# A change to a kernel

A Trainium2 kernel in raw Bass. Each change is traced through the code before it is run; then its result is given, and at the end why.

## The inputs

From the reference program:

~~~python
kernel_name = 'mk_adj_resnorm_d2_adj_r2_647af6'
_drawn_inputs = setup_inputs
def setup_inputs(seed: int=0):
    np.random.seed(seed)
    _w = jnp.asarray
    def _rec_inputs():
        import jax
        import jax.numpy as jnp
        _gk = jax.random.key(seed)
        x = -0.000929 + 1 * jax.random.normal(jax.random.fold_in(_gk, 1), (4096, 128), jnp.float32)
        _a = jax.random.bernoulli(jax.random.fold_in(_gk, 2), 0.00390625, (4096, 4096))
        adj = _a.astype(jnp.int32)
        return (x, adj)
    x, adj = _rec_inputs()
    def _L0_gnn_setup():
        import jax, jax.numpy as jnp
        import numpy as np
        from jax import lax
        N = 4096
        D = 128
        CHUNK = 128
        key = jax.random.key(seed)
        k1, k2 = jax.random.split(key)
        x = jax.random.normal(k1, (N, D), dtype=jnp.float32)
        adj = jax.random.randint(k2, (N, N), 0, 2, dtype=jnp.int32)
        return {'x': x, 'adj': adj}
    _L0_gnn_all = _L0_gnn_setup()
    _L0_gnn_in = {k: v for k, v in _L0_gnn_all.items() if k in ()}
    del _L0_gnn_all
    def _L1_gnn_setup():
        import jax, jax.numpy as jnp
        import numpy as np
        N = 4096
        IN = 128
        OUT = 128
        THR = 0.0001
        ALPHA = 0.2
        NEG = -1000000000.0
        key = jax.random.key(seed)
        k1, k2, k3, k4 = jax.random.split(key, 4)
        inp = jax.random.normal(k1, (N, IN), jnp.float32)
        W = jax.random.normal(k2, (IN, OUT), jnp.float32) * (1.414 * np.sqrt(2.0 / (IN + OUT)))
        a = jax.random.normal(k3, (2 * OUT, 1), jnp.float32) * (1.414 * np.sqrt(2.0 / (2 * OUT + 1)))
        adj = jax.random.randint(k4, (N, N), 0, 2, jnp.int32)
        return {'input': inp, 'W': W, 'a': a, 'adj': adj, 'M': N}
    _L1_gnn_all = _L1_gnn_setup()
    _L1_gnn_in = {k: v for k, v in _L1_gnn_all.items() if k in ('W', 'a')}
    del _L1_gnn_all
    return {'x': x, 'adj': adj, 'L1_gnn_W': _L1_gnn_in['W'], 'L1_gnn_a': _L1_gnn_in['a']}
def setup_inputs(seed=0):
    import zlib
    import numpy as np
    out = dict(_drawn_inputs(seed))
    spreads = {}
    factors = {}
    for name, (base, spread) in spreads.items():
        noise = np.random.default_rng([zlib.crc32(name.encode()), seed]).standard_normal(out[name].shape)
        drawn = base * np.exp(spread * noise) if base else spread * noise
        out[name] = jnp.asarray(drawn.astype(out[name].dtype))
    for name, factor in factors.items():
        out[name] = (out[name] * factor).astype(out[name].dtype)
    return out
~~~

## The kernel

This version passes the check below. Parts that the changes do not touch are left out, as marked.

~~~python
from contextlib import ExitStack
import concourse.bass as bass
import concourse.mybir as mybir
ALU = mybir.AluOpType
ACT = mybir.ActivationFunctionType
AX = mybir.AxisListType
F32, BF16, I32, U32 = mybir.dt.float32, mybir.dt.bfloat16, mybir.dt.int32, mybir.dt.uint32
FP8 = mybir.dt.float8e4
P = 128
N = 4096
D = 128
TILES = N // P
# ... lines 13 to 15 left out
SEG = 128
SEGS = N // SEG
PAIRS = SEGS // 2
NONE = SEG - 1
QUARTERS = 4
QUARTER = SEGS // QUARTERS
QPAIRS = QUARTER // 2
PARTS = [(0, 6), (6, 12), (12, 18), (18, 24), (24, 28), (28, 32)]
# ... lines 24 to 45 left out
EXTRA = 10
SLOTS = DIRECT + EXTRA
ABSENT = -(2.0 ** 64)
# ... lines 49 to 87 left out
        self.eng, self.sem, self.per, self.base, self.k = eng, sem, per, turn * per, 0
    def __call__(self, instruction, passed=None):
# ... lines 90 to 98 left out
        self.eng, self.sem, self.n = eng, sem, 0
# ... lines 100 to 105 left out
def build(nc, x, adj, W, a, out, adjT, x1_all, h_all, d_all, v_all):
    with ExitStack() as ctx:
# ... lines 108 to 111 left out
        def sem(name):
            return ctx.enter_context(nc.semaphore(name))
        ident = sb("ident", [P, P])
        ones = sb("ones", [P, P])
        before = sb("before", [P, P])
# ... lines 117 to 123 left out
        code_row = sb("code_row", [P, SEGS, CODES], BF16)
# ... lines 125 to 134 left out
        seg16 = sb("seg16", [P, SEGS, BLOCKS])
# ... lines 136 to 139 left out
        adj_in = sb("adj_in", [P, QUARTERS, GT, QUARTER * SEG], BF16)
        at_home = sb("at_home", [P, SEGS * ROWS // 4 + SEGS * (D + 2)])
        hot = sb("hot", [P, 4, ROWS], BF16)
        x_split = sb("x_split", [P, 3, SEGS, D], BF16)
        acc = sb("acc", [P, 2, ROWS])
        accm = sb("accm", [P, 2, ROWS])
        codes = sb("codes", [P, GT, SEGS, CODES])
        keys2 = sb("keys2", [P, 2, SEGS * BLOCKS])
# ... lines 148 to 180 left out
        h_seg = sb("h_seg", [P, SEGS, HPAD])
# ... lines 182 to 188 left out
        r_col = sb("r_col", [P, SEGS])
# ... lines 190 to 200 left out
        base = sb("base", [P, 2])
        exact_at = sb("exact_at", [P, 4])
        exact_idx = sb("exact_idx", [P, QUARTERS + 2], U32)
        rf_col = sb("rf_col", [P, SEGS])
# ... lines 205 to 212 left out
        at = at_home[:, 0:SEGS * ROWS // 4].bitcast(FP8).rearrange("p (s i) -> p s i", i=ROWS)
        at_flat = at_home[:, 0:SEGS * ROWS // 2]
        at_end = SEGS * ROWS // 4
        codes2 = at_home[:, at_end:at_end + GT * SEGS * CODES].rearrange("p (t s c) -> p t s c", t=GT, s=SEGS)
        codes_of = [codes2, codes]
        h_f = at_home[:, at_end:at_end + SEGS * (D + 2)].rearrange("p (s c) -> p s c", s=SEGS)
        adj_flat = adj_in[:, :, :, :].rearrange("p q t n -> p (q t n)").bitcast(F32)
# ... lines 220 to 243 left out
        G_flat = G[:, :, :].rearrange("p k d -> p (k d)")
        h_flat = h_seg[:, :, :].rearrange("p s c -> p (s c)")[:, 0:N]
        d_chunks = [G_flat, h_flat]
        h_rows = h_flat.rearrange("p (t d) -> p t d", d=D)
        d_acc, d_max, d_x, h_own = y[:, 0, :], y[:, 1, :], y[:, 2, :], y[:, 3, :]
        d_y0, d_x1, d_x1T, d_hsum = own[:, 0, :], own[:, 1, :], own[:, 2, :], own[:, 3, :]
        d_u, d_upos, d_uneg, d_uexp = (gmax[:, t, :] for t in range(GT))
        d_wT = [CT[:, 0:P], CT[:, P:2 * P]]
        d_h = sb("d_h", [P, 3])
        d_hh = x1w[:, 0, :]
        d_stats, d_mv, d_std, d_rstd = stats[:, 0, :], mv[:, 0, :], std[:, 0:1], rstd[:, 0:1]
        d_s = sb("d_s", [P, 16])
        cnt, d_has, mx, nmx, zs, d_rz, topa, d_gate, sgn = (d_s[:, i:i + 1] for i in range(9))
        s_all = sb("s_all", [P, TILES])
        psR = ps("psR", [P, 2, 512])
        psS = ps("psS", [P, 2, 1024])
        psC = ps("psC", [P, 512])
        psA = ps("psA", [P, 512])
        psT = psS[:, :, 512:1024]
        turn_home = psA[:, :].bitcast(BF16).rearrange("p (s i) -> p s i", s=2)
        code_home = psC[:, 0:GT * QUARTER * CODES].rearrange("p (t s c) -> p t s c", t=GT, s=QUARTER)
        ex_turn_home = [bank.bitcast(BF16).rearrange("p (s e) -> p s e", e=P)
                        for bank in (psA[:, :], psC[:, :], psR[:, 1, :], psT[:, 1, :])]
# ... lines 267 to 277 stand in the diff
        split_mid = sem("split_mid")
        split_rest2 = sem("split_rest2")
        split_low = sem("split_low")
        adj_loaded = [sem(f"adj_loaded{b}") for b in range(QUARTERS)]
        turned = sem("turned")
        at_ready = sem("at_ready")
        at_stored = [sem(f"at_stored{k}") for k in range(QUARTERS)]
        direct_read = sem("direct_read")
        ranked = sem("ranked")
        hot_ready = sem("hot_ready")
        filled = [sem(f"filled{b}") for b in range(2)]
        free = [sem(f"free{b}") for b in range(2)]
        coded = sem("coded")
        codes_copied = sem("codes_copied")
        codes_read = sem("codes_read")
        hot_used = sem("hot_used")
        dve_step = sem("dve_step")
        list_ready = sem("list_ready")
        extra_known = sem("extra_known")
        placed = sem("placed")
        gathered = sem("gathered")
        extra_gathered = sem("extra_gathered")
        extra_ready = sem("extra_ready")
# ... lines 301 to 333 left out
        ex_loaded = [sem(f"ex_loaded{c}") for c in range(QUARTERS)]
# ... lines 335 to 388 left out
        adj_g = adj.bitcast(U32).rearrange("(g t p) n -> g p t n", t=GT, p=P)
        adj_q = adj.bitcast(U32).rearrange("n (q c) -> (n q) c", q=QUARTERS)
# ... lines 391 to 400 left out
        xs = h_seg[:, :, :].rearrange("p s c -> p (s c)")[:, 0:SEGS * D].rearrange("p (s d) -> p s d", d=D)
        def wait_fill(eng, use):
            i = FILL[use]
            eng.wait_ge(filled[i % 2], i // 2 + 1)
            return i % 2
        def regions(use):
            i = FILL[use]
            if i >= TAIL_START:
                return psS[:, 0, 0:ROWS], psS[:, 1, 0:ROWS]
            return psS[:, i % 2, 0:ROWS], psS[:, i % 2, ROWS:2 * ROWS]
        def wait_taken(eng, what, g):
            i = FILL[what, g, 0]
            eng.wait_ge(free[i % 2], i // 2 + 1)
        block = ctx.enter_context(nc.Block())
        @block.sync
        def _(sp):
            def store_quarter(g, k):
                sp.wait_ge(at_ready, g * PAIRS + (k + 1) * QPAIRS)
                sp.dma_start(adjT[g][:, k * QUARTER:(k + 1) * QUARTER, :], at[:, k * QUARTER:(k + 1) * QUARTER, :]
                             ).then_inc(at_stored[k], 16)
            def load_own(g):
                if g:
                    sp.wait_ge(own_used, g)
                sp.dma_start(own[:, :, :], x_g[g]).then_inc(own_loaded, 16)
            def store_x1(g):
# ... lines 426 to 439 stand in the diff
                sp.dma_start(a3[:, 2:3], a[0:D, :]).then_inc(weights_loaded, 16)
            load_own(0)
            for g in range(GROUPS):
                for k in range(QUARTERS):
                    store_quarter(g, k)
                    if k == 0 and g >= 3:
                        store_x1(g - 3)
                    if k == 3 and g >= 2:
                        load_own(g - 1)
            def load_at(i):
                g, k = ORDER[i]
                s0, s1 = PARTS[k]
                if i < RING:
                    for q in range(i * PART // QUARTER, min(((i + 1) * PART - 1) // QUARTER, QUARTERS - 1) + 1):
                        sp.wait_ge(coded, (GROUPS - 1) * QUARTERS + q + 1)
                        sp.wait_ge(at_stored[q], 16 * GROUPS)
                else:
                    sp.wait_ge(w_ready, i - RING + 1)
                sp.dma_start(at_ring[i % RING][:, 0:s1 - s0, :], adjT[g][:, s0:s1, :]).then_inc(at_loaded[i % RING], 16)
            def load_x1(g):
                if g >= 2:
                    sp.wait_ge(x1_used, g - 1)
# ... lines 462 to 502 left out
                    sp.sem_inc(sp_passed, 1)
                sp.dma_start(d_rows, d_all.rearrange("n c -> (n c)").partition_broadcast(P)).then_inc(d_rows_loaded, 16)
                sp.dma_start(v_rows, v_all.rearrange("n c -> (n c)").partition_broadcast(P)).then_inc(d_rows_loaded, 16)
                sp.dma_start(h_rows, h_all.rearrange("(t p) d -> p t d", p=P)).then_inc(d_rows_loaded, 16)
                with sp.Fori(0, TILES) as t:
                    sp.dma_start(d_adj, adj_t[t]).then_inc(e_tile_loaded, 16)
                    sp.dma_start(d_x, x1_t[t]).then_inc(e_tile_loaded, 16)
                    sp.dma_start(h_own, h_t[t]).then_inc(e_tile_loaded, 16)
                    sp.wait_ge(e_y_ready, t + 1)
                    sp.dma_start(out_t[t], d_x1).then_inc(e_out_stored, 16)
                    sp.wait_ge(e_out_stored, 16 * (t + 1))
                    sp.sem_inc(sp_passed, 1)
            sp.wait_ge(ex_stored, 16)
            sp.wait_ge(flag_ready, 1)
            with sp.If(sp.value_load(flag_int[0:1, 0:1], min_val=0, max_val=1) > 0):
                dense()
        @block.gpsimd
        def _(pool):
            def load_adj(g, k):
                if g >= GROUPS:
                    return
                if g:
                    pool.wait_ge(turned, (g - 1) * PAIRS + (k + 1) * QPAIRS)
# ... lines 526 to 532 stand in the diff
                      allow_small_or_imprecise_dtypes=True).then_inc(consts_pool, 1)
            pool.iota(code_val[:, :], [[-BLOCK, BLOCKS - 1]], base=0, channel_multiplier=1,
                      allow_small_or_imprecise_dtypes=True).then_inc(consts_pool, 1)
            pool.iota(block_id[:, :], [[1, BLOCKS]], base=0, channel_multiplier=0,
                      allow_small_or_imprecise_dtypes=True).then_inc(consts_pool, 1)
            pool.iota(seg16[:, :, :], [[16, SEGS], [0, BLOCKS]], base=0, channel_multiplier=0,
                      allow_small_or_imprecise_dtypes=True).then_inc(consts_pool, 1)
            pool.iota(place_iota[:, :], [[1, P]], base=1 - P, channel_multiplier=0,
# ... lines 541 to 551 stand in the diff
                pool.memset(G[:, 0:DIRECT * GT, :], ABSENT).then_inc(blanked, 1)
            def blank_extra(g):
                if g:
                    pool.wait_ge(extra_ready, g)
                pool.memset(G[:, DIRECT * GT:DIRECT * GT + EXTRA, :], ABSENT).then_inc(blanked, 1)
            def gather_direct(g, tiles):
                pool.wait_ge(list_ready, g + 1)
                pool.wait_ge(blanked, 2 * g + 1)
                for t in tiles:
                    for k in range(DIRECT):
                        pool.indirect_dma_start(
                            out=G[:, k * GT + t, :], out_offset=None, in_=x,
                            in_offset=bass.IndirectOffsetOnAxis(ap=idx[:, t, k:k + 1], axis=0),
                            bounds_check=N - 1, oob_is_err=False).then_inc(gathered, 16)
            def gather_extra(g, ks):
                wait_taken(pool, "index", g + 1)
                pool.wait_ge(blanked, 2 * g + 2)
                for k in ks:
                    pool.indirect_dma_start(
                        out=G[:, DIRECT * GT + k, :], out_offset=None, in_=x,
                        in_offset=bass.IndirectOffsetOnAxis(ap=idx_extra[:, k:k + 1], axis=0),
                        bounds_check=N - 1, oob_is_err=False).then_inc(extra_gathered, 16)
            for g in range(GROUPS + 1):
                load_adj(g + 1, 0)
                load_adj(g + 1, 1)
# ... lines 577 to 579 left out
                load_adj(g + 1, 2)
# ... lines 581 to 583 left out
                load_adj(g + 1, 3)
# ... lines 585 to 587 left out
            for c in range(QUARTERS):
                pool.indirect_dma_start(
                    out=ex_adj[:, c * QUARTER * SEG:(c + 1) * QUARTER * SEG], out_offset=None,
                    in_=adj_q, in_offset=bass.IndirectOffsetOnAxis(ap=exact_idx[:, c:c + 1], axis=0)).then_inc(ex_loaded[c], 16)
            pool.wait_ge(ex_listed, 2)
            pool.wait_ge(x1_stored, 16 * GROUPS)
            pool.indirect_dma_start(
                out=ex_x1, out_offset=None, in_=x1_all,
                in_offset=bass.IndirectOffsetOnAxis(ap=exact_idx[:, QUARTERS:QUARTERS + 1], axis=0)).then_inc(ex_rows, 16)
            pool.wait_ge(ex_out_ready, 1)
            pool.wait_ge(out_stored[0], 16 * (GROUPS // 2))
            pool.wait_ge(out_stored[1], 16 * (GROUPS // 2))
            pool.indirect_dma_start(
                out=out, out_offset=bass.IndirectOffsetOnAxis(ap=exact_idx[:, QUARTERS + 1:QUARTERS + 2], axis=0),
                in_=ex_out, in_offset=None, bounds_check=N - 1, oob_is_err=False).then_inc(ex_stored, 16)
            pool.wait_ge(ex_stored, 16)
        @block.scalar
        def _(act):
            def copy_turned_weights():
                b = wait_fill(act, ("turned_weights", 0, 0))
                nc.scalar.copy(wT[:, :], psS[:, b, 0:P]).then_inc(free[b], 1)
            def copy_weight_sums():
                b = wait_fill(act, ("weight_sums", 0, 0))
# ... lines 611 to 616 stand in the diff
                    act.wait_ge(split_rest2, k + 1)
                nc.scalar.copy(x_split[:, i, s0:s1, :], xs[:, s0:s1, :]).then_inc((split_high, split_mid, split_low)[i], 1)
            def evict(p):
                if p >= GROUPS * PAIRS:
                    return
                g, u = p // PAIRS, p % PAIRS
                act.wait_ge(turned, p + 1)
                if g and u % QPAIRS == 0:
                    act.wait_ge(coded, (g - 1) * QUARTERS + u // QPAIRS + 1)
                    act.wait_ge(at_stored[u // QPAIRS], 16 * g)
                nc.scalar.copy(at[:, 2 * u:2 * u + 2, :], turn_home, saturate=True).then_inc(at_ready, 1)
            def heat(g, s):
                n = g * SEGS + s
                act.wait_ge(ranked, n + 1)
                if n >= 4:
                    act.wait_ge(hot_used, n - 3)
                nc.scalar.activation(hot[:, n % 4, :], psR[:, n % 2, :], ACT.Relu, bias=is_none[:, :]).then_inc(hot_ready, 1)
            def copy_codes(q):
                g, k = q // QUARTERS, q % QUARTERS
                act.wait_ge(coded, q + 1)
                if g >= 2 and k == 0:
                    act.wait_ge(codes_read, g - 1)
                nc.scalar.copy(codes_of[g % 2][:, :, k * QUARTER:(k + 1) * QUARTER, :].rearrange("p t s c -> p t (s c)"),
                               psC[:, 0:GT * QUARTER * CODES].rearrange("p (t c) -> p t c", t=GT)).then_inc(codes_copied, 1)
            def copy_turns(g):
                b = wait_fill(act, ("turns", g, 0))
                places, rows = regions(("turns", g, 0))
                if g - 2 < GROUPS:
                    last = nc.scalar.copy(CT[:, :], places)
                if g - 3 >= 0:
                    last = nc.scalar.copy(x1T[:, (g - 3) * ROWS:(g - 2) * ROWS], rows)
                last.then_inc(free[b], 1)
            def deviation(g):
                act.wait_ge(var_ready, g + 1)
                nc.scalar.sqrt(std[:, :], mv[:, :, 1]).then_inc(std_ready, 1)
            def save_heads(g):
                b = wait_fill(act, ("heads", g + 3, 0))
                for i, bank in enumerate(regions(("heads", g + 3, 0))):
# ... lines 655 to 667 stand in the diff
                wait_taken(act, "heads", GROUPS - 1 + n)
                nc.scalar.activation(r_col[:, s0:s1], h_seg[:, s0:s1, DCOL], ACT.Exp, bias=cols[:, 0:1], scale=1.0 - ALPHA
                                     ).then_inc(cols_ready, 1)
                nc.scalar.activation(h_f[:, s0:s1, ZCOL], h_seg[:, s0:s1, DCOL], ACT.Exp, bias=cols[:, 1:2], scale=ALPHA
                                     ).then_inc(cols_ready, 1)
                nc.scalar.activation(h_f[:, s0:s1, TCOL], h_seg[:, s0:s1, DCOL], ACT.Exp, bias=cols[:, 2:3],
                                     scale=ALPHA - STEEP).then_inc(cols_ready, 1)
            def spread_rho(g):
                if g < BEGUN:
                    b = wait_fill(act, ("spread", g, 0))
                    from_ps, done = regions(("spread", g, 0))[0], free[b]
                else:
                    act.wait_ge(s_spread, g - BEGUN + 1)
                    act.wait_ge(relu_ready, SEGS_DONE[AT[g - 3, NPARTS - 1]])
                    from_ps, done = psS[:, 0, 0:ROWS], rho_ready
                nc.scalar.activation(rho[g % 3], from_ps, ACT.Exp, bias=cols[:, 3:4], scale=1.0 - ALPHA).then_inc(done, 1)
            def relu_part(i):
                g, k = ORDER[i]
                s0, s1 = PARTS[k]
                home = wbuf[i % WEIGHTS_AHEAD]
                if i >= WEIGHTS_AHEAD:
                    act.wait_ge(w_used, i - WEIGHTS_AHEAD + 1)
                elif i == 0:
                    act.wait_ge(turned, GROUPS * PAIRS)
                elif i == 2:
                    wait_fill(act, ("select", GROUPS - 1, PAIRS - 1))
                if k == 0:
                    if g < BEGUN:
                        wait_taken(act, "spread", g)
                    else:
                        act.wait_ge(rho_ready, g - BEGUN + 1)
                if g == 0:
                    act.wait_ge(cols_ready, 3 * max(1, k - 1))
                for s in range(s0, s1):
                    nc.scalar.activation(home[:, s - s0, :], rho[g % 3], ACT.Relu, bias=minus1[:, :],
                                         scale=r_col[:, s:s + 1]).then_inc(relu_ready, 1)
            for g in range(GROUPS):
# ... lines 705 to 714 stand in the diff
                        copy_weight_sums()
                    if g * PAIRS + u and u % QPAIRS == 0:
                        copy_codes((g * PAIRS + u) // QPAIRS - 1)
                    if g >= 3 and u == 1:
                        deviation(g - 3)
                    if g >= 2 and u == 3:
                        copy_turns(g)
                    if g >= 3 and u == 5:
                        save_heads(g - 3)
                    if g == GROUPS - 1 and u == 11:
                        act.wait_ge(shift_ready, 1)
                        scales(0)
                        spread_rho(0)
                    if g == GROUPS - 1 and u == 13:
                        spread_rho(1)
                    evict(g * PAIRS + u + 2)
            copy_codes(GROUPS * QUARTERS - 1)
            deviation(GROUPS - 3)
            def logs(g):
                act.wait_ge(zt_ready, g + 1)
                nc.scalar.activation(lnzt[:, :, :], zt[:, :, :], ACT.Ln, bias=zero1[:, :]).then_inc(lnzt_ready, 1)
            def uexp(g):
# ... lines 737 to 778 left out
            for c in range(1, QUARTERS):
                for s in range(c * QUARTER, (c + 1) * QUARTER):
# ... lines 781 to 795 left out
                    nc.scalar.copy(s_all[:, bass.ds(t, 1)], psR[:, 0, SCOL:SCOL + 1])
                    nc.scalar.copy(d_h[:, 0:1], psR[:, 0, DCOL:DCOL + 1])
                    nc.scalar.activation(sgn, psR[:, 0, VCOL:VCOL + 1], ACT.Sign).then_inc(act_step, 1)
                    act.wait_ge(act_step, t + 1)
                    nc.scalar.square(d_h[:, 1:2], sgn).then_inc(d_h_saved, 1)
                with act.Fori(0, TILES) as t:
                    act.wait_ge(e_logits_ready, t + 1)
                    nc.scalar.activation(d_p, d_z, ACT.Exp, bias=nmx, accum_out=zs).then_inc(e_exp_ready, 1)
                    for c in range(TILES):
                        act.wait_ge(e_turned, TILES * t + c + 1)
                        nc.scalar.copy(d_wT[c % 2], psT[:, 0, 0:P]).then_inc(e_turn_copied, 1)
                    act.wait_ge(e_neg_ready, t + 1)
                    nc.scalar.activation(d_uexp, d_uneg, ACT.Exp).then_inc(e_uexp_ready, 1)
                    act.wait_ge(e_var_ready, t + 1)
                    nc.scalar.sqrt(d_std, d_mv[:, 1:2]).then_inc(e_std_ready, 1)
            act.wait_ge(ex_stored, 16)
            act.wait_ge(flag_ready, 1)
            with act.If(act.value_load(flag_int[0:1, 0:1], min_val=0, max_val=1) > 0):
                dense()
        @block.tensor
        def _(pe):
            def turn(p):
                if p >= GROUPS * PAIRS:
# ... lines 819 to 827 stand in the diff
                for i in range(2):
                    at_col = (2 * u + i - k * QUARTER) * SEG
                    for t in range(GT):
                        mm = nc.tensor.transpose(turn_home[:, i, t * P:(t + 1) * P], adj_in[:, k, t, at_col:at_col + SEG],
                                                 ident_bf[:, :])
                mm.then_inc(turned, 1)
            def rank(n):
                if n >= GROUPS * SEGS:
                    return
                pe.wait_ge(at_ready, n // 2 + 1)
                if n >= 2:
                    pe.wait_ge(hot_ready, n - 1)
                nc.tensor.matmul(psR[:, n % 2, :], first[:, :], at[:, n % SEGS, :], start=True, stop=True
                                 ).then_inc(ranked, 1)
            def claim(use):
                i = FILL[use]
                if i >= 2:
                    pe.wait_ge(free[i % 2], i // 2)
                if i >= TAIL_START:
                    pe.wait_ge(free[(i - 1) % 2], (i - 1) // 2 + 1)
                return i % 2
            def select(g, s):
                n = g * SEGS + s
                i = FILL["select", g, s // 2]
                b = claim(("select", g, s // 2)) if s % 2 == 0 else i % 2
                if n < SEGS and s % QUARTER == 0:
                    pe.wait_ge(split_low, s // QUARTER + 1)
# ... lines 855 to 860 left out
            def code(g, s):
                n = g * SEGS + s
                q, j = n // QUARTER, n % QUARTER
                if j == 0:
                    if q:
                        pe.wait_ge(codes_copied, q)
                    nc.tensor.matmul(psC[:, 0:GT * QUARTER * CODES], two_ones[0:2, :],
                                     code_row[0:2, s:s + QUARTER, :].rearrange("p s c -> p (s c)").unsqueeze(1)
                                     .to_broadcast([2, GT, QUARTER * CODES]), start=True, stop=False, skip_group_check=True)
# ... lines 870 to 876 left out
                if j == QUARTER - 1:
# ... lines 878 to 975 left out
            for g in range(GROUPS):
                for u in range(PAIRS):
                    n = g * SEGS + 2 * u
# ... lines 979 to 1003 left out
            def weigh(i):
                g, k = ORDER[i]
                s0, s1 = PARTS[k]
                home = wbuf[i % WEIGHTS_AHEAD]
                if k == 0:
                    if g == 0:
                        pe.wait_ge(hot_ready, GROUPS * SEGS)
# ... lines 1011 to 1013 left out
                    elif g == 2:
                        pe.wait_ge(codes_copied, GROUPS * QUARTERS)
# ... lines 1016 to 1021 left out
                for s in range(s0, s1):
                    for t in range(GT):
                        at_col = t % 2 * HPAD
                        mm = nc.tensor.matmul(sums_home[g % 3][t // 2][:, at_col:at_col + D + 2],
                                              home[:, s - s0, t * P:(t + 1) * P], h_f[:, s, :],
                                              start=(s == 0 and t % 2 == 0), stop=(s == SEGS - 1), skip_group_check=True)
# ... lines 1028 to 1087 left out
            def ex_turn(c):
                pe.wait_ge(ex_loaded[c], 16)
                for s in range(QUARTER):
                    mm = nc.tensor.transpose(ex_turn_home[c][:, s, :], ex_adj[:, (c * QUARTER + s) * SEG:
                                                                            (c * QUARTER + s + 1) * SEG], ident_bf[:, :])
                mm.then_inc(ex_turned, 1)
            def ex_weigh(c):
                pe.wait_ge(ex_w_ready, c + 1)
                for s in range(c * QUARTER, (c + 1) * QUARTER):
                    mm = nc.tensor.matmul(psR[:, 0, 0:D], ex_rise[:, s, :], h_seg[:, s, 0:D], start=(s == 0),
                                          stop=(s == SEGS - 1))
                if c == QUARTERS - 1:
# ... lines 1100 to 1113 left out
                    nc.tensor.transpose(psT[:, 0, 0:P], d_x1, ident[:, :]).then_inc(d_x1_turned, 1)
                    pe.wait_ge(d_x1T_copied, t + 1)
                    nc.tensor.matmul(psR[:, 0, 0:HCOLS], d_x1T, w_aug[:, :], start=True, stop=True
                                     ).then_inc(d_h_ready, 1)
                pe.wait_ge(d_rows_loaded, 48)
                pe.sem_inc(e_turn_copied, 1)
                with pe.Fori(0, TILES) as t:
                    pe.wait_ge(e_weights_ready, t + 1)
                    for c in range(TILES):
                        pe.wait_ge(e_turn_copied, TILES * t + c + 1)
                        nc.tensor.transpose(psT[:, 0, 0:P], d_p[:, c * P:(c + 1) * P], ident[:, :]
                                            ).then_inc(e_turned, 1)
                        pe.wait_ge(e_turn_copied, TILES * t + c + 2)
                        mm = nc.tensor.matmul(psR[:, 0, 0:D], d_wT[c % 2], h_rows[:, c, :],
                                              start=(c == 0), stop=(c == TILES - 1))
                    mm.then_inc(e_sum_ready, 1)
            pe.wait_ge(ex_stored, 16)
            pe.wait_ge(flag_ready, 1)
            with pe.If(pe.value_load(flag_int[0:1, 0:1], min_val=0, max_val=1) > 0):
                dense()
        @block.vector
        def _(dve):
# ... lines 1136 to 1142 stand in the diff
            V.memset(minus1[:, :], -1.0)
            V.memset(zero1[:, :], 0.0)
            V.memset(w_aug[:, D:D + 2], 0.0)
            V.memset(base[:, :], 0.0)
            V.memset(suspect[:, :], 0.0)
            V.memset(has_extra[:, :], 0.0)
            V.memset(code_row[:, :, :], 0.0)
            V.memset(code_base[:, COUNT:PICKS], 1.0)
            V.memset(code_base[:, PICKS:CODES], 0.0)
            dve.wait_ge(consts_pool, 7)
            V.tensor_scalar(ident[:, :], before[:, :], 0.0, None, ALU.is_equal).then_inc(consts_dve, 1)
            V.tensor_scalar(is_none[:, :], part_id[:, :], float(NONE), None, ALU.is_equal)
            V.tensor_scalar(is_row[:, 0:1], part_id[:, :], 0.0, None, ALU.is_equal)
            V.tensor_scalar(is_row[:, 1:2], part_id[:, :], 1.0, None, ALU.is_equal)
            V.tensor_scalar(is_source[:, :], part_id[:, :], float(NONE), None, ALU.is_lt).then_inc(consts_dve, 1)
            dve.wait_ge(consts_dve, 5)
            V.tensor_scalar(before[:, :], before[:, :], 0.0, None, ALU.is_lt).then_inc(consts_dve, 1)
            dve.wait_ge(consts_dve, 6)
            V.tensor_copy(ident_bf[:, :], ident[:, :])
            V.tensor_copy(before_bf[:, :], before[:, :])
            V.tensor_tensor(first[:, 0:NONE], ident[:, 0:NONE], before[:, 0:NONE], ALU.subtract)
            V.tensor_scalar(first[:, NONE:P], before[:, NONE:P], -1.0, None, ALU.mult).then_inc(consts_dve, 1)
# ... lines 1165 to 1169 left out
            after(m2)
            m4 = mark(V.tensor_tensor(code_in[:, :], code_in[:, :], code_int[:, :].bitcast(F32), ALU.mult))
            after(m4)
            V.tensor_scalar(code_base[:, 0:BLOCKS - 1], code_in[:, :], is_source[:, :], None, ALU.mult)
            m = mark(V.tensor_scalar(code_base[:, BLOCKS - 1:BLOCKS], code_in[:, BLOCKS - 2:BLOCKS - 1], is_none[:, :], None,
                                     ALU.mult))
            m6 = mark(V.tensor_scalar(block_id[:, :], block_id[:, :], is_row[:, 1:2], None, ALU.mult))
            after(m6)
            V.scalar_tensor_tensor(out=code_row[:, :, 0:BLOCKS], in0=seg16[:, :, :], scalar=is_row[:, 0:1],
                                   in1=block_id[:, :].unsqueeze(1).to_broadcast([P, SEGS, BLOCKS]),
                                   op0=ALU.mult, op1=ALU.add)
            after(m)
            m = mark(V.tensor_copy(codebook[:, :], code_base[:, :]))
            after(m)
            m = mark(V.memset(code_base[:, COUNT:COUNT + 1], 0.0))
            m = mark(V.memset(code_base[:, BLOCKS - 1:BLOCKS], 0.0))
            after(m)
            V.memset(taken_book[:, PICKS:CODES], -1.0)
            V.tensor_scalar(taken_book[:, 0:PICKS], code_base[:, 0:PICKS], is_source[:, :], -1.0, ALU.mult, ALU.mult
                            ).then_inc(consts_dve, 1)
            def split_off(k, i):
                s0, s1 = k * QUARTER, (k + 1) * QUARTER
# ... lines 1192 to 1198 stand in the diff
            merge_mark = [0]
            last_max = [None]
            def best(g, u):
                b = wait_fill(dve, ("select", g, u))
                if u == 0:
                    if g:
                        after(merge_mark[0])
                    V.tensor_copy(acc_flat, psS[:, b, :]).then_inc(free[b], 1)
                else:
                    dve.wait_ge(free[last_max[0][0]], last_max[0][1])
                    V.tensor_tensor(acc_flat, acc_flat, psS[:, b, :], ALU.max).then_inc(free[b], 1)
                last_max[0] = (b, FILL["select", g, u] // 2 + 1)
            def join(g):
                dve.wait_ge(free[last_max[0][0]], last_max[0][1])
                if g >= 2:
                    i = FILL["index", g, 0]
                    dve.wait_ge(filled[i % 2], i // 2 + 1)
                merge_mark[0] = mark(V.tensor_tensor(accm[:, g % 2, :], acc[:, 0, :], acc[:, 1, :], ALU.max))
            top_mark = {}
            def count(g):
                dve.wait_ge(codes_copied, (g + 1) * QUARTERS)
                tiles = slice(g * GT, (g + 1) * GT)
# ... lines 1221 to 1234 left out
            def decode(g, half):
                after(top_mark[GT - 1] if half == 0 else half_mark[0])
# ... lines 1237 to 1243 left out
                if half == 0:
# ... lines 1245 to 1255 left out
                    half_mark[0] = mark(V.tensor_scalar(code_at[:, :, :], seg_of[:, :, :], float(16 * BLOCK - SEG),
# ... lines 1257 to 1317 left out
            def direct_max(g, half):
                if half == 0:
# ... lines 1320 to 1330 left out
            def extra_rows(g):
                dve.wait_ge(extra_gathered, 16 * EXTRA * (g + 1))
                at0 = DIRECT * GT
                half = EXTRA // 2
                a = mark(V.tensor_tensor(G[:, at0:at0 + half, :], G[:, at0:at0 + half, :], G[:, at0 + half:at0 + 2 * half, :],
# ... lines 1336 to 1393 left out
                a = mark(V.tensor_reduce(ext3[:, 1:2], h_seg[:, :, DCOL], AX.X, ALU.min))
                V.tensor_reduce(ext3[:, 2:3], h_seg[:, :, SCOL], AX.X, ALU.max)
                after(a)
                a = mark(V.tensor_scalar(ext3[:, 1:2], ext3[:, 1:2], -1.0, None, ALU.mult))
                after(a)
                V.tensor_tensor(spread3[:, :, :], ident[:, :].unsqueeze(1).to_broadcast([P, 3, P]),
                                ext3[:, :].unsqueeze(2).to_broadcast([P, 3, P]), ALU.mult).then_inc(lim_ready, 1)
            def take_ranges():
                b = wait_fill(dve, ("range", 0, 0))
                V.tensor_reduce(lim[:, :], regions(("range", 0, 0))[1][:, 0:3 * P].rearrange("p (k c) -> p k c", c=P), AX.X,
                                ALU.max).then_inc(free[b], 1)
                wait_taken(dve, "range", 0)
                V.tensor_tensor(chk[:, 0:1], lim[:, 0:1], lim[:, 1:2], ALU.add)
                V.tensor_tensor(chk[:, 1:2], lim[:, 0:1], lim[:, 2:3], ALU.add)
                mark(V.tensor_tensor(chk[:, 11:12], lim[:, 0:1], shift[:, :], ALU.subtract))
            def row_columns():
                V.tensor_scalar(h_seg[:, :, ROW_COL], row_id[:, :], -1.0, float(N), ALU.mult, ALU.add)
                V.tensor_tensor(rf_col[:, :], r_col[:, :], h_f[:, :, ZCOL], ALU.mult).then_inc(ex_cols_ready, 1)
            def scale_part(k):
                s0, s1 = PARTS[k]
                dve.wait_ge(cols_ready, 3 * max(1, k - 1))
                V.tensor_tensor(h_f[:, s0:s1, 0:D], h_seg[:, s0:s1, 0:D],
# ... lines 1416 to 1423 stand in the diff
                            count(g - 1)
                            if g >= 2:
                                make_lists(g - 2, 2)
                        if u == 1 and g >= 3:
                            normalise(g - 3)
                        if u in (2, 3) and g >= 2:
                            direct_max(g - 2, u - 2)
                        if 4 <= u < 8:
                            top_keys(g - 1, u - 4)
                        if u in (8, 9):
                            decode(g - 1, u - 8)
                        if u in (10, 11):
                            make_lists(g - 1, u - 10)
                        if u == 12 and g >= 2:
                            extra_rows(g - 2)
                        if u == 13 and g >= 2:
                            take_route(g - 2)
                        if u == 13:
                            place_extras(g - 1)
                        if u == 14 and g >= 2:
                            aggregate(g - 2)
                        if u == 14:
# ... lines 1446 to 1624 left out
            a = mark(V.tensor_scalar(exact_at[:, 0:1], info[:, ROW_COL:ROW_COL + 1], 1.0, -float(QUARTERS), ALU.max, ALU.mult))
# ... lines 1626 to 1628 left out
            V.tensor_scalar(exact_idx[:, QUARTERS + 1:QUARTERS + 2], info[:, ROW_COL:ROW_COL + 1], -1.0, float(N), ALU.mult,
                            ALU.add)
            after(a)
            V.tensor_scalar(exact_idx[:, 0:QUARTERS], place_iota[:, P - QUARTERS:P], exact_at[:, 0:1],
                            float(QUARTERS * N + QUARTERS - 1), ALU.add, ALU.add).then_inc(ex_listed, 1)
            after(c)
            V.tensor_scalar(exact_idx[:, QUARTERS:QUARTERS + 1], exact_at[:, 1:2], float(N), None, ALU.add
# ... lines 1636 to 1646 left out
            def of_sources(cols_of, c):
                return cols_of[:, c * QUARTER:(c + 1) * QUARTER].unsqueeze(2).to_broadcast([P, QUARTER, P])
            def of_rows(row):
                return row.unsqueeze(1).to_broadcast([P, QUARTER, P])
            def quarter(home, c):
                return home[:, c * QUARTER:(c + 1) * QUARTER, :]
# ... lines 1653 to 1715 left out
            V.tensor_scalar(junk[:, :, :].rearrange("p t c -> p (t c)")[:, 0:SEGS], h_seg[:, :, VCOL], 0.0, 0.0,
# ... lines 1717 to 1725 left out
            V.tensor_scalar(flag_cols[:, 1:2], chk[:, 2:3], float(TILES * SEGS), None, ALU.add)
# ... lines 1727 to 1739 left out
            def dense_max(t):
                step = Steps(dve, d_max_step, DENSE_MAX_STEPS, t)
                dve.wait_ge(d_tile_loaded, 32 * (t + 1))
                V.tensor_scalar(d_bias, d_adj, 0.0, ABSENT, ALU.is_equal, ALU.mult)
                V.memset(d_acc, ABSENT)
# ... lines 1745 to 1813 left out
def kernel(**inputs):
# ... lines 1815 to 1825 left out
    args.append(nc.dram_tensor("adjT_dram", (GROUPS, P, SEGS, ROWS), _mybir.dt.float8e4, kind="Internal").ap())
    for name, cols in ("x1_dram", D), ("h_dram", D), ("d_dram", 1), ("v_dram", 1):
        args.append(nc.dram_tensor(name, (N, cols), _mybir.dt.float32, kind="Internal").ap())
# ... lines 1829 to 1831 left out
~~~

## The check

Each version is built for the chip and then run in the instruction-level simulator with its race detector on. The run must end, and the outputs must be finite and agree with the reference within bounds. A version can fail by a data race, a semaphore race, a deadlock, NaN or inf, wrong values, a read of memory that it has not written, or a refusal by the build. The simulator fills memory that was never written with NaN and refuses most reads of bytes that still belong to an earlier tile.

## Change 1, to the kernel above

~~~diff
--- before.py
+++ after.py
@@ -267,11 +267,11 @@
         sums_home = [[psR[:, 0, :], psR[:, 1, :]], [psT[:, 0, :], psT[:, 1, :]], [psA[:, :], psC[:, :]]]
         consts_pool = sem("consts_pool")
         consts_dve = sem("consts_dve")
-        adj_first = sem("adj_first")
+        adj_first = [sem(f"adj_first{k}") for k in range(QUARTERS)]
         weights_loaded = sem("weights_loaded")
         w_aug_ready = sem("w_aug_ready")
-        x_blank = sem("x_blank")
-        x_loaded = [sem("x_first"), sem("x_loaded")]
+        x_blank = [sem("x_blank_first"), sem("x_blank_rest")]
+        x_loaded = [sem(f"x_loaded{k}") for k in range(QUARTERS)]
         blanked = sem("blanked")
         split_high = sem("split_high")
         split_rest = sem("split_rest")
@@ -426,14 +426,19 @@
                 sp.wait_ge(x1_ready, g + 1)
                 sp.dma_start(x1_g[g], x1w[:, :, :]).then_inc(x1_stored, 16)
             x_s = x.rearrange("(s p) d -> p s d", p=SEG)
-            def load_x(i, s0, s1):
-                sp.dma_start(xs[0:96, s0:s1, :], x_s[0:96, s0:s1]).then_inc(x_loaded[i], 16)
-                sp.wait_ge(x_blank, i + 1)
-                sp.dma_start(xs[96:112, s0:s1, :], x_s[96:112, s0:s1]).then_inc(x_loaded[i], 16)
-                sp.dma_start(xs[112:NONE, s0:s1, :], x_s[112:NONE, s0:s1]).then_inc(x_loaded[i], 16)
-            load_x(0, 0, QUARTER)
-            sp.wait_ge(adj_first, 16)
-            load_x(1, QUARTER, SEGS)
+            def load_x(k):
+                s0, s1 = k * QUARTER, (k + 1) * QUARTER
+                sp.dma_start(xs[0:96, s0:s1, :], x_s[0:96, s0:s1]).then_inc(x_loaded[k], 16)
+                sp.wait_ge(x_blank[min(k, 1)], 1)
+                sp.dma_start(xs[96:112, s0:s1, :], x_s[96:112, s0:s1]).then_inc(x_loaded[k], 16)
+                sp.dma_start(xs[112:NONE, s0:s1, :], x_s[112:NONE, s0:s1]).then_inc(x_loaded[k], 16)
+            load_x(0)
+            sp.wait_ge(adj_first[0], 16)
+            load_x(1)
+            sp.wait_ge(adj_loaded[0], 16)
+            load_x(2)
+            sp.wait_ge(adj_first[1], 16)
+            load_x(3)
             sp.dma_start(w_aug[:, 0:D], W).then_inc(weights_loaded, 16)
             with nc.allow_non_contiguous_dma("two columns of 128"):
                 sp.dma_start(a3[:, 0:1], a[D:2 * D, :]).then_inc(weights_loaded, 16)
@@ -526,7 +531,14 @@
                 pool.dma_start(adj_in[:, k, :, :], adj_g[g][:, :, k * QUARTER * SEG:(k + 1) * QUARTER * SEG]
                                ).then_inc(adj_loaded[k], 16)
             half = QUARTER * SEG // 2
-            pool.dma_start(adj_in[:, 0, :, 0:half], adj_g[0][:, :, 0:half]).then_inc(adj_first, 16)
+            def load_first(k):
+                c = k * QUARTER * SEG
+                pool.dma_start(adj_in[:, k, :, 0:half], adj_g[0][:, :, c:c + half]).then_inc(adj_first[k], 16)
+            def load_second(k):
+                c = k * QUARTER * SEG
+                pool.dma_start(adj_in[:, k, :, half:2 * half], adj_g[0][:, :, c + half:c + 2 * half]
+                               ).then_inc(adj_loaded[k], 16)
+            load_first(0)
             pool.iota(before[:, :], [[-1, P]], base=0, channel_multiplier=1,
                       allow_small_or_imprecise_dtypes=True).then_inc(consts_pool, 1)
             pool.iota(part_id[:, :], [[0, 1]], base=0, channel_multiplier=1,
@@ -541,11 +553,14 @@
                       allow_small_or_imprecise_dtypes=True).then_inc(consts_pool, 1)
             pool.iota(row_id[:, :], [[P, TILES]], base=0, channel_multiplier=1,
                       allow_small_or_imprecise_dtypes=True).then_inc(consts_pool, 1)
-            pool.wait_ge(adj_first, 16)
-            pool.dma_start(adj_in[:, 0, :, half:2 * half], adj_g[0][:, :, half:2 * half]).then_inc(adj_loaded[0], 16)
+            load_second(0)
+            pool.wait_ge(consts_pool, 7)
+            pool.memset(xs[96:P, QUARTER:SEGS, :], ABSENT).then_inc(x_blank[1], 1)
             for k in range(1, QUARTERS):
+                pool.wait_ge(adj_first[k - 1], 16)
+                load_first(k)
                 pool.wait_ge(adj_loaded[k - 1], 16)
-                load_adj(0, k)
+                load_second(k)
             def blank_direct(g):
                 if g:
                     pool.wait_ge(direct_read, g)
@@ -611,6 +626,8 @@
                 nc.scalar.copy(w_aug[:, DCOL:HCOLS], psS[:, b, 0:3]).then_inc(free[b], 1)
             def split(k, i):
                 s0, s1 = k * QUARTER, (k + 1) * QUARTER
+                if i == 0:
+                    act.wait_ge(x_loaded[k], 48)
                 if i == 1:
                     act.wait_ge(split_rest, k + 1)
                 if i == 2:
@@ -655,13 +672,11 @@
                     save = nc.scalar.copy(h_seg[:, g * GT + 2 * i:g * GT + 2 * i + 2, 0:HCOLS],
                                           bank[:, 0:2 * HPAD].rearrange("p (t c) -> p t c", c=HPAD)[:, :, 0:HCOLS])
                 save.then_inc(free[b], 1)
-            act.wait_ge(x_loaded[0], 48)
             split(0, 0)
-            split(0, 1)
-            split(0, 2)
             act.wait_ge(consts_pool, 7)
             act.wait_ge(consts_dve, 5)
             evict(0)
+            split(0, 1)
             evict(1)
             def scales(n):
                 s0, s1 = BATCHES[n]
@@ -705,10 +720,10 @@
                 for u in range(PAIRS):
                     heat(g, 2 * u)
                     heat(g, 2 * u + 1)
-                    if g == 0 and u < 12 and u % 4 < 3:
-                        if u == 0:
-                            act.wait_ge(x_loaded[1], 48)
-                        split(u // 4 + 1, u % 4)
+                    if g == 0 and u == 0:
+                        split(0, 2)
+                    if g == 0 and u < 12 and u % 4:
+                        split(u // 4 + 1, u % 4 - 1)
                     if g == 0 and u == 6:
                         copy_turned_weights()
                     if g == 0 and u == 8:
@@ -819,9 +834,9 @@
                     return
                 g, u = p // PAIRS, p % PAIRS
                 k = u // QPAIRS
-                if p == 0:
-                    pe.wait_ge(adj_first, 16)
-                if u % QPAIRS == 0 and p or p == 2:
+                if g == 0 and u % QPAIRS == 0:
+                    pe.wait_ge(adj_first[k], 16)
+                if u % QPAIRS == (2 if g == 0 else 0):
                     pe.wait_ge(adj_loaded[k], 16 * (g + 1))
                 if p:
                     pe.wait_ge(at_ready, p)
@@ -1136,7 +1151,7 @@
             V = nc.vector
             own_t = Tally(dve, dve_step)
             mark, after = own_t.mark, own_t.after
-            V.memset(xs[96:P, 0:QUARTER, :], ABSENT).then_inc(x_blank, 1)
+            V.memset(xs[96:P, 0:QUARTER, :], ABSENT).then_inc(x_blank[0], 1)
             V.memset(ones[:, :], 1.0).then_inc(consts_dve, 1)
             V.memset(two_ones[:, :], 1.0).then_inc(consts_dve, 1)
             V.memset(a3[:, 1:2], 1.0).then_inc(consts_dve, 1)
@@ -1192,7 +1207,6 @@
                 dve.wait_ge((split_high, split_mid)[i], k + 1)
                 V.tensor_tensor(xs[:, s0:s1, :], xs[:, s0:s1, :], x_split[:, i, s0:s1, :], ALU.subtract
                                 ).then_inc((split_rest, split_rest2)[i], 1)
-            V.memset(xs[96:P, QUARTER:SEGS, :], ABSENT).then_inc(x_blank, 1)
             split_off(0, 0)
             split_off(0, 1)
             acc_flat = acc[:, :, :].rearrange("p b i -> p (b i)")
@@ -1416,8 +1430,8 @@
                                 h_f[:, s0:s1, ZCOL:ZCOL + 1].to_broadcast([P, s1 - s0, D]), ALU.mult).then_inc(h_scaled, 1)
             for g in range(GROUPS):
                 for u in range(PAIRS):
-                    if g == 0 and u < 12 and u % 4 < 2:
-                        split_off(u // 4 + 1, u % 4)
+                    if g == 0 and u < 12 and u % 4 in (1, 2):
+                        split_off(u // 4 + 1, u % 4 - 1)
                     best(g, u)
                     if g >= 1:
                         if u == 0:
~~~

### Trace

1. The hunks in order.
 - Semaphores: `adj_first` becomes four, `x_blank` two, `x_loaded` four; six more in all.
 - SP: `load_x(k)` runs per quarter, with waits on `adj_first[0]`, `adj_loaded[0]`, `adj_first[1]` between the calls.
 - Pool: `load_first(k)` and `load_second(k)`, each 512 columns of `adj_in[:, k]`.
 - Pool: no wait before `load_second(0)`; the blanking memset of `xs[96:P, QUARTER:SEGS]` arrives here; the loop loads in halves.
 - ACT: `split(k, 0)` waits `x_loaded[k]`; `split(0,1)` and `split(0,2)` move later; splits of k=1..3 move to u%4 = 1,2,3.
 - PE `turn`: waits per half of a quarter for g=0.
 - DVE: `x_blank[0]`; the second memset is removed; `split_off` moves to u%4 = 1,2.

2. Constants: SEGS=32, QUARTER=8, PAIRS=16, QPAIRS=4. `half = QUARTER * SEG // 2` = 512 columns = 4 segments = 2 pairs. So pairs 0 and 1 of a quarter read the first half, and pairs 2 and 3 the second.

3. Does PE wait for the right half? For g=0, u=0,4,8,12 take `pe.wait_ge(adj_first[k], 16)`. The second condition, `u % QPAIRS == (2 if g == 0 else 0)`, gives u=2,6,10,14 `adj_loaded[k]` >= 16. At p=5 (k=1, u%4=1) the columns are `(2*5+i-8)*128` = 256 and 384, up to 512: first half. At p=6 they start at 512: second half, after its wait. Pair 15 needs k=3, columns 768 to 1023, covered by the wait at u=14. For g>=1, u%4=0 waits `16*(g+1)`; each quarter got one increment of 16 in g=0 (`load_second`) and one per later `load_adj`. The counts match.

4. Can a later load overwrite a half still in use, or share a semaphore in flight? `load_adj(1, k)` waits `turned` >= (k+1)*4, set by the last transpose of that quarter, which PE issued after both half waits. So both first-group DMAs into that quarter have landed before `adj_loaded[k]` takes its second 16. For k=3 the pool itself never waits on `adj_loaded[3]`, but PE's wait at u=14 precedes `turned` 16. `adj_first[k]` has a single DMA. The Trainium skill's DMA page warns that two in-flight DMAs on one semaphore can mix their counts; here no two do on the `adj` semaphores. The three `load_x(k)` DMAs share one, but it is waited at its full 48.

5. `load_second(0)` starts with `load_first(0)` possibly in flight. They write columns 512..1023 and 0..511, disjoint, with different semaphores. Nothing needs them ordered.

6. The removed DVE memset: who now writes partition 127 of quarters 1..3? `pool.memset(xs[96:P, QUARTER:SEGS, :], ABSENT).then_inc(x_blank[1], 1)`. It follows `pool.wait_ge(consts_pool, 7)`: the iotas are before, part_id, code_val, block_id, seg16, place_iota, row_id, seven increments, so it passes. `load_x(1)` first writes partitions 0..95, disjoint from the memset, then waits `x_blank[min(k, 1)]` = `x_blank[1]` before 96..111 and 112..126. k=2 and 3 wait on the same value, in SP order. GpSimd writing SBUF float32 is legal, and no PSUM is involved. ACT reads after `x_loaded[k]` 48, whose DMAs SP issued after the memset's increment, so partition 127 is ordered too. Quarter 0 stays with DVE and `x_blank[0]`.

7. Is the DMA of xs ordered with DVE's in-place subtraction? `split(k,0)` waits `x_loaded[k]`, increments `split_high`; `split_off(k,0)` waits `split_high` k+1, then writes. `split_rest` lets ACT read again, `split_mid` lets DVE write, `split_rest2` lets ACT take the low part. The increments come in k order, so each threshold names one quarter.

8. Start-up deadlock? ACT: `split(0,0)`, `evict(0)`, `split(0,1)`, `evict(1)`, heats 0 and 1, `split(0,2)`. `evict(0)` needs `turned` 1, which needs the half load and DVE's constants; the constants precede `split_off(0,0)` on DVE. `split(0,1)` needs `split_off(0,0)`, which needs only `split_high` 1. `split_off(0,1)` needs `split_mid` 1, then feeds `split(0,2)`. No step there needs PE beyond `turned` 1.

9. PE's `select(0,0)` waits `split_low` 1, now after heats 0 and 1. If PE issued `select(0,0)` before `rank(1)`, heat 1 could never run. The PE loop is left out. `rank` returns for n >= GROUPS*SEGS, so it is called ahead of the loop index; with a lead of at least one, `rank(1)` stands before `select(0,0)`. The printed lines show no cycle here, though the exact order is not visible.

10. Middle trips, u=1..3. ACT u=1: heats 2,3, then `split(1,0)`. DVE u=1: `split_off(1,0)` before `best(0,1)`. ACT u=2: heats 4,5 need `hot_used` 1 and 2, then `split(1,1)` needs `split_off(1,0)`, which follows only `best(0,0)`. ACT u=3: `split(1,2)` needs `split_off(1,1)` at DVE u=2, after `best(0,1)`, whose pair is already required by heats 6,7 (`hot_used` 3 and 4). PE's `select(0,8)` at u=4 waits `split_low` 2, produced at ACT u=3.

11. Could the fills of weights close a cycle at u=6..8? ACT u=7 `split(2,2)` needs `split_off(2,1)` at DVE u=6, after `best(0,5)`. Heat 15 needs `hot_used` 12, so select pair 5 is already issued and done; `best(0,5)` then waits on nothing of ACT u=7. `split_off(2,1)` needs `split_mid` 3 from ACT u=6. The pattern ends at u=11: `split(3,2)` needs DVE u=10, after `best(0,9)`; heat 23 needs `hot_used` 20, pair 9. `select(0,24)` at u=12 finds `split_low` 4. No cycle.

12. SP: its new waits concern Pool only, and Pool's loop through k=3 waits only on its own DMAs and iotas. The weights arrive later, after `adj_first[1]`, still without depending on PE. SP's wait on `adj_loaded[0]` 16 can be met only by the first load, since `load_adj(1, 0)` comes after Pool's own wait for it.

13. Six more semaphores count against the 256 on the core, of which some are reserved; the declarations are partly left out, so the total cannot be formed.

14. No fault appears. The riskiest new access is Pool's blanking memset, closed by `sp.wait_ge(x_blank[min(k, 1)], 1)` followed by `act.wait_ge(x_loaded[k], 48)`. The remaining doubt is the unprinted PE order around `select(0,0)`. The forecast is that the version will pass.

Verdict before the run: it passes the check (chance of passing: 88 in 100).

### Result

The version passed the check. It also gave the right result on a Trainium2 chip.

## Why change 1 passed

A near version failed with a data race:

~~~text
RaceCondition: Serialization hazard (Pool instruction with Q7 core 6 writing SBUF partitions 96-111 then Pool instruction with Q7 core 0 writing SBUF partitions 96-111): the earlier instruction is Pool instruction #13 and engine Pool is only synchronized with Pool instructions through #4 when the current instruction issues; two Q7 cores both reading, or both writing, the same 16 SBUF partitions at the same time can corrupt data and hang the Pool engine (seen on trn2 hardware). Make the Pool engine wait for the earlier instruction's completion before it issues the current one.
Earlier instruction:
[cut]
~~~

From that version to this one:

~~~diff
--- before.py
+++ after.py
@@ -555,4 +555,5 @@
                       allow_small_or_imprecise_dtypes=True).then_inc(consts_pool, 1)
             load_second(0)
+            pool.wait_ge(consts_pool, 7)
             pool.memset(xs[96:P, QUARTER:SEGS, :], ABSENT).then_inc(x_blank[1], 1)
             for k in range(1, QUARTERS):
~~~

The place that could most easily have broken is the blanking memset that moved from DVE to Pool: `pool.memset(xs[96:P, QUARTER:SEGS, :], ABSENT)`. The message gives the rule: two Q7 cores must not write the same 16 SBUF partitions at once. Cores are counted from the operand's start partition. The iotas into tiles that start at partition 0 put core 6 on partitions 96-111; the memset starts at 96, so its core 0 writes 96-111. The bytes differ, yet the partitions are the same.

Program order on Pool does not hold the cores back. As the Trainium skill's GPSIMD page states, each core starts the next instruction when its own share is done. `pool.wait_ge(consts_pool, 7)` supplies the order, since each of the seven printed iotas increments `consts_pool` once.

The near version differs only by lacking that line, and its message names exactly this pair of cores, with Pool synchronized only through #4 while the earlier write is #13. The message is cut before it names the two instructions, but the added wait counts only the iotas' increments, and the memset is the printed Pool write that starts at partition 96. Before the change DVE did this memset, and the other printed Pool memsets start at partition 0, so core 6 writes 96-111 in them as in the iotas.

The trace in hindsight. The forecast was right, but its reasons miss the rule that decides the case. Step 6 quotes `pool.wait_ge(consts_pool, 7)` and only counts that it "passes"; it never asks what the wait protects. Step 14 rightly names the memset as the riskiest access, then closes it with `sp.wait_ge(x_blank[min(k, 1)], 1)` and `act.wait_ge(x_loaded[k], 48)`. Those order the DMAs and ACT's reads, not Pool's cores against its own iotas. Step 8 ends with a false sentence, that no step there needs PE beyond `turned` 1: in the order it lists, `evict(1)` waits for `turned` 2 and heats 0 and 1 wait for `ranked` 1 and 2, all from PE. Step 6 is also loose where it says that SP issued the `x_loaded[k]` DMAs after the memset's increment: the 0..95 DMA of `load_x(1)` is issued before that wait, though the count of 48 still needs the two DMAs behind it. The recounts hold, among them seven iotas, six added semaphores, `hot_used` 12 and 20. Step 9 rests on the left-out PE loop and step 13 on left-out declarations; the run and the chip result settle both doubts.

To carry over. When a compute instruction moves to Pool with an operand that starts above partition 0, map its cores from that start partition and check that Pool waits for the completion of earlier Pool instructions whose other cores touch the same 16 partitions in the same way, both reading or both writing.
